# A change to a kernel

A Trainium2 kernel in raw Bass. Each change is traced through the code before it is run; then its result is given, and at the end why.

## The inputs

From the reference program:

~~~python
kernel_name = 'mk_gnn_resnorm_d4_gnn_r32_4f6c92'
~~~

The reference program's inputs, by name, type and shape:

~~~text
x: float32 [50000, 128]
src: int32 [25000]
dst: int32 [25000]
edge_attr_64: float32 [25000, 64]
L0_gnn_W1: float32 [128, 64]
L0_gnn_al1: float32 [4, 16]
L0_gnn_ar1: float32 [4, 16]
L0_gnn_b1: float32 [64]
L0_gnn_W2: float32 [64, 128]
L0_gnn_al2: float32 [1, 128]
L0_gnn_ar2: float32 [1, 128]
L0_gnn_b2: float32 [128]
L1_gnn_W: float32 [128, 128]
L1_gnn_b: float32 [128]
L2_gnn_W1: float32 [192, 128]
L2_gnn_b1: float32 [128]
L2_gnn_W2: float32 [128, 128]
L2_gnn_b2: float32 [128]
L2_gnn_Wm: float32 [128, 128]
L2_gnn_bm: float32 [128]
L2_gnn_Wx: float32 [128, 128]
L2_gnn_bx: float32 [128]
L2_gnn_Ws: float32 [128, 128]
L2_gnn_bs: float32 [128]
L3_gnn_W: float32 [128, 128]
L3_gnn_att: float32 [1, 256]
L3_gnn_bias: float32 [128]
~~~

## The kernel

This version passes the check below. Parts that the changes do not touch are left out, as marked.

~~~python
from contextlib import ExitStack
import concourse.bass as bass
from concourse import mybir
F32 = mybir.dt.float32
BF16 = mybir.dt.bfloat16
I32 = mybir.dt.int32
U32 = mybir.dt.uint32
U8 = mybir.dt.uint8
ALU = mybir.AluOpType
ACT = mybir.ActivationFunctionType
X = mybir.AxisListType.X
P = 128
N, E, F = 50000, 25000, 128
HEADS, HID = 4, 16
HF = HEADS * HID
FW = HF + HEADS
PW = FW + HEADS
HW = HF + 1
EF = 64
GT = 4
GE = GT * P
NG = -(-E // GE)
NT = NG * GT
# ... lines 24 to 26 left out
RING = 4
# ... lines 28 to 42 left out
def program(nc, x, src, dst, ea, W1, al1, ar1, b1, W2, al2, ar2, b2, L1W, L1b,
            M1, m1, M2, m2, Mm, bm, Mx, bx, Ms, bs, W3, att, b4, out):
    def dram(name, shape, dt=F32):
        return nc.dram_tensor(name, shape, dt, kind="Internal").ap()
    hidden_t = dram("hidden_t", (N, HW))
    x1_t = dram("x1_t", (N, F))
    x3_t = dram("x3_t", (N, F))
# ... lines 50 to 55 left out
    with ExitStack() as ctx:
        def sb(name, shape, dt=F32):
            return ctx.enter_context(nc.sbuf_tensor(name, shape, dt))
# ... lines 59 to 62 left out
        before = sb("before", [P, NQ])
        after = sb("after", [P, NQ])
# ... lines 65 to 86 left out
        b1c = sb("b1c", [HF, 4])
# ... lines 88 to 91 left out
        hcol = sb("hcol", [HF, P])
        hconst = sb("hconst", [P, DK, HW])
# ... lines 94 to 110 left out
        endd = sb("endd", [P, 2])
        cont = sb("cont", [P, EP], U8)
        idx = sb("idx", [P, 4, NT + 8], I32)
# ... lines 114 to 120 stand in the diff
            return big[:, start * GE:start * GE + n]
        bload = part(0, 2 * F).rearrange("p (n f) -> p n f", f=F)
        alb = part(1, 2 * F).rearrange("p (n f) -> p n f", f=F)
        e_src, e_dst, e_prev, e_next = (part(2 + n, CH).bitcast(I32) for n in range(4))
# ... lines 125 to 134 left out
        ring = sb("ring", [P, RING, 2, GT, F])
        ringf = ring[:, :, :, :, :].rearrange("p r a t f -> p r a (t f)")
        outr = sb("outr", [P, RING, GT, F])
        outf = outr[:, :, :, :].rearrange("p r t f -> p r (t f)")
# ... lines 139 to 151 left out
        wide = [blocks[n].rearrange("p (h c) -> p h c", h=HEADS) for n in (0, 1, 2, 9, 4, 5, 6)]
# ... lines 153 to 173 left out
        alpha = sb("alpha", [P, NT, HEADS])
        own = sb("own", [P, NT])
        carry = sb("carry", [P, 4, HEADS])
# ... lines 177 to 183 left out
        def S(name):
            return sem_of(shared(name)[0])
        SHARED = {
            "in": (4, {"a": 2 * GT * 16, "c": GT * 16, "e": GT * 16, "g": GT * 16}),
# ... lines 188 to 194 stand in the diff
            "z": (1, {"d": 1, "e": 1, "f": 1, "h": 1}),
            "din": (4, {"n": 32, "m": 32}),
            "var": (1, {"d": 1, "e": 1, "f": 1, "h": 1}),
# ... lines 198 to 204 left out
        def shared(name):
            tag, _, kind = name.partition("_")
            slot = kind[-1] if kind[-1:].isdigit() else ""
            kind = kind[:-1] if slot else kind
# ... lines 209 to 215 stand in the diff
                    return "g_" + kind + slot, start
                start += per * uses
        def wait(eng, name, n):
            sem_name, start = shared(name)
            eng.wait_ge(sem_of(sem_name), n + start)
            if eng is nc.sync and not isinstance(n, int):
                pause(eng)
        def pause(eng):
            pass
        phases = {}
        def arrive(eng):
            phases[eng] = phases.get(eng, 0) + 1
            eng.drain().then_inc(phase, 1)
        def barrier(eng):
            arrive(eng)
            eng.wait_ge(phase, 5 * phases[eng])
        def groups(eng, step):
            for g in range(NG):
                step(g // RING, g % RING)
        def pipeline(eng, stages, between=()):
            least, most = min(lag for lag, _ in stages), max(lag for lag, _ in stages)
            parts = len(between)
            ends = {RING * (1 + (BODIES - 1) * (n + 1) // parts): between[n] for n in range(parts)}
            for g in range(least, NG + most):
                if g in ends:
                    ends[g]()
                for lag, stage in stages:
                    if 0 <= g - lag < NG:
                        stage((g - lag) // RING, (g - lag) % RING)
        def count(eng, name, i, j, lag=0, per=1):
            n = RING * i + j + 1 - lag
            if isinstance(n, int) and n <= 0:
                return
            wait(eng, name, n * per)
        def slot_done(eng, name, i, j, per, lag=0):
            n = i + 1 - lag
            if isinstance(n, int) and n <= 0:
                return
            wait(eng, f"{name}{j}", n * per)
        class Chain:
            def __init__(self, eng, name):
                self.eng, self.sem, self.n, self.base, self.per = eng, S(name), 0, 0, None
# ... lines 258 to 268 left out
            def hold(self):
                self.eng.wait_ge(self.sem, self.base + self.n)
# ... lines 271 to 273 left out
        def four(g):
            return bass.ds(g * GT, GT)
# ... lines 276 to 281 left out
        def prep_sync(sp):
# ... lines 283 to 309 left out
            for to, frm in edges:
                sp.dma_start(to, frm).then_inc(S("edges"), 16)
            for to, frm in loads:
                sp.dma_start(to, frm).then_inc(w, 16)
# ... lines 314 to 332 left out
        def prep_tensor(pe):
# ... lines 334 to 343 left out
            for m in range(6):
                if m % 2 == 0 and m:
                    pe.wait_ge(S("torow"), m)
# ... lines 347 to 350 left out
            pe.wait_ge(S("torow"), 6)
# ... lines 352 to 368 left out
            nc.tensor.matmul(bank[4][:, 0:HW], hcol[:], W2x[:, 0:HW], start=True, stop=True).then_inc(S("hrow0"), 1)
        rowsrc = [cv[:, 0, :], cv[:, 2, :], cv[:, 3, :], cv[:, 4, :], last, cv[:, 5, :]]
        raw4 = [msg[:, 0, n, :] for n in range(4)]
        def prep_vector(v):
# ... lines 373 to 398 left out
            for to, frm in ((penf, keepf), (penb, keepb), (headp, head), (tailp, tail)):
                c.do(v.tensor_scalar(to[:], frm[:], -1.0, BIG, ALU.add, ALU.mult))
# ... lines 401 to 424 left out
            for m in range(6):
                v.wait_ge(S("rowps"), m + 1)
                to = idx[:, m, GT:GT + NT] if m < 4 else (lastR if m == 4 else invR)[:, :]
                to = to.rearrange("p (q r) -> p r q", r=2)
# ... lines 429 to 435 stand in the diff
            for n, to in ((0, W1x[:, HF:FW]), (1, W1r[:])):
                c.link(v.tensor_tensor(tmpw[:, 0:HF], W1x[:, 0:HF], alb[:, 0, n * HF:(n + 1) * HF], ALU.mult))
                c.link(v.tensor_reduce(to, tmpw[:, 0:HF].rearrange("p (h d) -> p h d", h=HEADS), X, ALU.add))
            c.do(v.tensor_copy(W2x[:, 0:HF], ident[0:HF, 0:HF]))
            for n in range(2):
                c.link(v.tensor_tensor(tmpw[0:HF, :], W2_s[0:HF, :], hT[0:HF, 0, n, 0:F], ALU.mult))
                c.link(v.tensor_reduce(W2x[:, HF + n:HF + n + 1], tmpw[0:HF, :], X, ALU.add))
# ... lines 443 to 476 left out
            v.tensor_scalar(hcol[:], ones[0:HF, :], b1c[:, 3:4], None, ALU.mult).then_inc(S("hcol"), 1)
            v.wait_ge(S("hrow0"), 1)
            for n in range(DK):
                c.do(v.tensor_copy(hconst[:, n, :], bank[4][:, 0:HW]))
            c.hold()
        def prep_scalar(a):
# ... lines 483 to 515 stand in the diff
                s = j % 2
                count(v, tag + "_z", i, j)
                for k in range(GT):
                    ins = v.bn_stats(stats[:, k, :], z[:, s, k, :])
                ins.then_inc(S(tag + "_bn"), 1)
            return stage
        def norm_var(v, tag):
            def stage(i, j):
                count(v, tag + "_bn", i, j)
                pause(v)
# ... lines 526 to 529 left out
        def norm_rate(v, tag):
            def stage(i, j):
                count(v, tag + "_sd", i, j)
                count(v, tag + "_row", i, j, 2)
                v.reciprocal(rn[:, j % 2, :, 0], sd[:, 0:GT]).then_inc(S(tag + "_rc"), 1)
            return stage
# ... lines 536 to 542 left out
        def norm_mask(v):
            def stage(i, j):
                s = j % 2
                count(v, "e_rm", i, j)
                v.tensor_tensor(rn[:, s], rn[:, s], lastR[:, four(RING * i + j)].unsqueeze(2).to_broadcast([P, GT, 2]),
# ... lines 548 to 552 left out
        def norm_apply(frm, to, sc):
            for k in range(GT):
                ins = nc.scalar.activation(to[:, k, :], frm[:, k, :], ACT.Identity,
# ... lines 556 to 558 left out
        def softmax_tensor(pe, turn, nh, lg, work, spread):
            ee, fs, bs_ = work[3], work[4], work[5]
            fm, bm_ = work[1], work[2]
            if spread is not None:
                kind = spread[0]
# ... lines 564 to 594 left out
        def softmax_vector(v, turn, nh, work, spread, guard, to):
# ... lines 596 to 607 left out
            if spread is not None:
                kind = spread[0]
# ... lines 610 to 683 left out
        def is_last(i):
            return isinstance(i, int) and i == BODIES
        def dense_load(sp, tag, i, j):
            if not is_last(i):
                sp.dma_start(xin[j], xmain[:, bass.ds((RING * i + j) * DK, DK), :]).then_inc(S(f"{tag}_din{j}"), 32)
# ... lines 689 to 697 left out
        def stat_turn(i, j):
            wait(nc.tensor, f"n_din{j}", 32 * (i + 1))
# ... lines 700 to 715 left out
        def statistics(v):
            def stage(i, j):
                s = j % 2
                cols = bass.ds((RING * i + j) * DK, DK)
                wait(v, f"n_din{j}", 32 * (i + 1))
                count(v, "n_moments", i, j, 1)
                for k in range(DK):
                    ins = v.bn_stats(stats[:, k, :], xin[j][:, k, :])
                ins.then_inc(S("n_seen"), 1)
                count(v, "n_cross", i, j, 2)
                for k in range(DP, DK):
                    for n in range(4):
                        at = (k - DP) * 4 + n
                        ins = v.tensor_tensor_reduce(waste[at // DK][:, at % DK, :], xin[j][:, k, :], biasc[:, n, :],
                                                     1.0 / F, 0.0, ALU.mult, ALU.add, dotv[:, s, k - DP, n:n + 1])
                ins.then_inc(S("n_dotv"), 1)
                count(v, "n_dmm", i, j)
                pause(v)
                v.tensor_copy(cross[:, bass.ds((RING * i + j) * DK, DP), :],
                              bank[4 + s][:, 0:4 * DP].rearrange("p (k n) -> p k n", n=4)).then_inc(S("n_dots"), 1)
                count(v, "n_dotv", i, j)
                pause(v)
                v.tensor_copy(cross[:, bass.ds((RING * i + j) * DK + DP, DK - DP), :], dotv[:, s]) \
                    .then_inc(S("n_cross"), 1)
                count(v, "n_seen", i, j)
                count(v, "n_stat", i, j, 2)
                pause(v)
                for k in range(DK):
                    ins = v.bn_aggr(mv[:, s, k, :], stats[:, k, :])
                ins.then_inc(S("n_moments"), 1)
                count(v, "n_moments", i, j)
                pause(v)
                v.tensor_copy(stat[:, cols, :], mv[:, s]).then_inc(S("n_stat"), 1)
            return stage
        def rates_vector(v):
            c = Chain(v, "rates_dve")
            var, w, r, root = temps
            def layer(n):
                def step():
                    c.hold()
                    c.link(v.scalar_tensor_tensor(var, cross[:, :, n], 2.0, w if n else stat[:, :, 1],
                                                  ALU.mult, ALU.add))
                    v.tensor_scalar(var, var, BB[:, 5 * n:5 * n + 1], None, ALU.add).then_inc(S("rates_var"), 1)
                    v.wait_ge(S("rates_root"), n + 1)
                    here = (rates[:, 0, :], r, rates[:, 3, :], rate4)[n]
                    c.link(v.reciprocal(here, rates[:, 2, :] if n == 1 else root))
                    for m in range(n + 1, 4):
                        c.do(v.scalar_tensor_tensor(cross[:, :, m], cross[:, :, m], BB[:, 4 * n + m:4 * n + m + 1],
                                                    here, ALU.add, ALU.mult))
                    if n < 3:
                        c.link(v.tensor_tensor(w, here, here, ALU.mult))
                        c.do(v.tensor_tensor(w, w, var, ALU.mult))
                    if n == 0:
                        c.do(v.scalar_tensor_tensor(rates[:, 1, :], stat[:, :, 0], -1.0, here, ALU.mult, ALU.mult))
                    if n == 2:
                        c.do(v.tensor_tensor(here, here, r, ALU.mult))
                    c.hold()
                return step
            return [layer(n) for n in range(4)]
        def rates_scalar(a):
            var, root = temps[0], temps[3]
            def layer(n):
                def step():
                    a.wait_ge(S("rates_var"), n + 1)
                    if n == 2:
                        a.wait_ge(S("rates_root"), 2)
                    nc.scalar.activation(rates[:, 2, :] if n == 1 else root, var, ACT.Sqrt, bias=epsc[:]) \
                        .then_inc(S("rates_root"), 1)
# ... lines 784 to 790 left out
        def last_sync(sp, tag):
            def load(i, j):
                count(sp, tag + "_y", i, j, RING)
                main, tail_too = last_columns(x3_t, i, j, tag)
                done = S(f"{tag}_in{j}")
                if tail_too:
                    sp.dma_start(ring[:, j, 1, 0:DTAIL, :], main).then_inc(done, 16)
                    sp.dma_start(ring[0:NTAIL, j, 1, DTAIL, :], x3_t[NJ * P:N, :]).then_inc(done, 16)
                else:
                    sp.dma_start(ring[:, j, 1, :, :], main).then_inc(done, 32)
            def store(i, j):
                count(sp, tag + "_y", i, j)
                main, tail_too = last_columns(out, i, j, tag)
                done = S(f"{tag}_out{j}")
                if tail_too:
                    sp.dma_start(main, y4[j][:, 0:DTAIL, :]).then_inc(done, 16)
                    sp.dma_start(out[NJ * P:N, :], y4[j][0:NTAIL, DTAIL, :]).then_inc(done, 16)
                else:
                    sp.dma_start(main, y4[j]).then_inc(done, 32)
            return load, store
        def last_ended(sp, tag):
            for j in range(RING):
                wait(sp, f"{tag}_out{j}", 32 * (BODIES + (j == 0)))
        def last_sum(v, tag):
            def stage(i, j):
                count(v, tag + "_y", i, j, RING)
                pause(v)
                start = (RING * i + j) * DH + (NG * DH if tag == "q" else 0)
                v.tensor_copy(rate[:, j, 0, 0:DH], rate4[:, bass.ds(start, DH)]).then_inc(S(tag + "_rate"), 1)
                wait(v, f"{tag}_in{j}", 32 * (i + 1))
                v.tensor_tensor(ring[:, j, 1], ring[:, j, 1], biasc[:, 3:4, :].to_broadcast([P, DH, F]), ALU.add) \
                    .then_inc(S(tag + "_s"), 1)
            return stage
        def last_rows(a, tag):
            def stage(i, j):
# ... lines 826 to 828 left out
                for k in range(DH):
                    ins = nc.scalar.activation(y4[j][:, k, :], ring[:, j, 1, k, :], ACT.Copy,
                                               scale=rate[:, j, 0, k:k + 1])
                ins.then_inc(S(tag + "_y"), 1)
            return stage
        def a_pool(pool):
# ... lines 835 to 845 stand in the diff
                if not is_last(i):
                    sp.dma_start(main[:, bass.ds((RING * i + j) * DK, DK), :], hconst[:]).then_inc(S("hfill"), 16)
                else:
                    sp.dma_start(main[:, NJ - DLAST:NJ, :], hconst[:, 0:DLAST, :]).then_inc(S("hfill"), 16)
                    sp.dma_start(hidden_t[NJ * P:N, :], hconst[0:NTAIL, 0, :]).then_inc(S("hfill"), 16)
            pipeline(sp, [(0, stat_load(sp)), (1, fill)])
            sp.wait_ge(S("cont_in"), 16)
            sp.wait_ge(S("hfill"), 16 * (NG + 1))
        def a_tensor(pe):
            def turn(i, j):
                wait(pe, f"a_in{j}", (i + 1) * 2 * GT * 16)
                count(pe, "a_xT", i, j, 1)
                for n in range(2):
                    for c in range(GT):
                        ins = nc.tensor.transpose(bank[2 + n][:, c * P:(c + 1) * P], ring[:, j, n, c, :], ident[:])
# ... lines 861 to 870 left out
            pipeline(pe, [(-1, stat_turn), (0, turn), (-1, stat_products), (0, project)])
        def a_scalar(a):
            def columns(i, j):
                s = j % 2
                slot_done(a, "a_in", i, j, 2 * GT * 16)
                a.dma_start(edge_row(xd_e, RING * i + j), ringf[:, j, 1, :]).then_inc(S(f"a_out{j}"), 16)
                count(a, "a_tr", i, j)
                count(a, "a_mm", i, j, 2)
                for n in range(2):
                    ins = nc.scalar.activation(xT[:, s, n, :], bank[2 + n][:], ACT.Copy)
                ins.then_inc(S("a_xT"), 1)
            def feats(i, j):
                s = j % 2
                count(a, "a_mm", i, j)
                pause(a)
                o = bank[6 + s][:, 0:GT * PW].rearrange("p (c f) -> p c f", f=PW)
                nc.scalar.activation(feat[:, four(RING * i + j), :], o[:, :, 0:FW], ACT.Copy)
                nc.scalar.activation(alpha[:, four(RING * i + j), :], o[:, :, FW:PW], ACT.Copy) \
                    .then_inc(S("a_feat"), 1)
            pipeline(a, [(-1, stat_columns), (0, columns), (0, feats)])
# ... lines 891 to 900 stand in the diff
            return t[bass.ds(g, 1)].rearrange("a p f -> (a p) f")
        def weigh(v, i, j, frm, width, heads, rev=False):
            s = j % 2
            g = RING * i + j
            if rev:
                g = NG - 1 - g
            if frm is None:
                slot_done(v, "h_xs", i, j, 16)
                pause(v)
                rowsv = ring[:, j, 0, :, 0:width]
            else:
                rowsv = frm[:, four(g), 0:width]
            o = msg[:, s, :, 0:width]
            if heads > 1:
                d = width // heads
                return v.tensor_tensor(o.rearrange("p t (h d) -> p t h d", h=heads),
                                       rowsv.rearrange("p t (h d) -> p t h d", h=heads),
                                       alpha[:, four(g), 0:heads].unsqueeze(3).to_broadcast([P, GT, heads, d]),
                                       ALU.mult)
            return v.tensor_tensor(o, rowsv, alpha[:, four(g), 0:1].to_broadcast([P, GT, width]), ALU.mult)
        def next_of(i, j):
            return (i, j + 1) if j + 1 < RING else (i + 1, 0)
        def scan_sum(v, tag, i, j, width, src_ap, dst_t, rev=False, op=None, c=None):
            s = j % 2
            g = RING * i + j
            m = cont[0:width, bass.ds(g * GE, GE)]
            o = dst_t[0:width, s, :]
            start = isinstance(i, int) and i == 0 and j == 0
            ini = 0.0 if start else (dst_t[0:width, 1 - s, 0:1] if rev else dst_t[0:width, 1 - s, GE - 1:GE])
            if rev:
                o, src_ap = o[:, ::-1], src_ap[:, ::-1]
            return v.tensor_tensor_scan(o, m, src_ap, ini, ALU.mult, ALU.add)
        def weighing(v, tag, frm, width, heads, rev=False):
            def stage(i, j):
                count(v, tag + "_tr", i, j, 2)
                pause(v)
                weigh(v, i, j, frm, width, heads, rev).then_inc(S(tag + "_msg"), 1)
            return stage
        def scanning(v, tag, width, rev=False):
            def stage(i, j):
                s = j % 2
                count(v, tag + "_tr", i, j)
                if not (isinstance(i, int) and i == 0 and j == 0):
                    count(v, tag + "_scan", i, j, 1)
                count(v, tag + "_mm", i, j, 2)
# ... lines 946 to 969 stand in the diff
                s = j % 2
                count(pe, tag + "_msg", i, j)
                count(pe, tag + "_scan", i, j, 2)
                pause(pe)
                for c in range(GT):
                    ins = nc.tensor.transpose(bank[s][0:width, c * P:(c + 1) * P], msg[:, s, c, 0:width], ident[:])
                ins.then_inc(S(tag + "_tr"), 1)
            return stage
        def b_tensor(pe):
            def project(i, j):
# ... lines 980 to 982 left out
                for c in range(GT):
                    ins = nc.tensor.matmul(bank[2 + s][:, c * (HF + 2):(c + 1) * (HF + 2)],
                                           hT[0:HF, s, 2, c * P:(c + 1) * P], W2x[:], start=True, stop=True)
                ins.then_inc(S("b_mm"), 1)
            pipeline(pe, [(0, turning(pe, "b", HF)), (1, project)])
        def b_scalar(a):
            def expo(i, j):
                s = j % 2
                count(a, "b_min", i, j)
                nc.scalar.activation(hT[0:HF, s, 1, :], hT[0:HF, s, 1, :], ACT.Exp).then_inc(S("b_exp"), 1)
            def rows(i, j):
                s = j % 2
                count(a, "b_mm", i, j)
                slot_done(a, "b_sc", i, j, GT * 16, 1)
                ps = bank[2 + s][:, 0:GT * (HF + 2)].rearrange("p (c f) -> p c f", f=HF + 2)
                nc.scalar.activation(outr[:, j, :, 0:HW], ps[:, :, 0:HW], ACT.Copy).then_inc(S("b_row"), 1)
                nc.scalar.activation(own[:, four(RING * i + j)], ps[:, :, HW], ACT.Copy).then_inc(S("b_er"), 1)
            pipeline(a, [(0, expo), (1, rows)], rates_scalar(a))
# ... lines 1001 to 1024 stand in the diff
                v.tensor_copy(rate[:, j], rates[:, :, bass.ds((RING * i + j) * DK, DK)]).then_inc(S("m_rate"), 1)
                wait(v, f"m_din{j}", 32 * (i + 1))
                v.tensor_tensor(xin[j], xin[j], spread_bias(0), ALU.add).then_inc(S("m_s1"), 1)
            def middle_sum(i, j):
# ... lines 1029 to 1038 left out
            def middle_rows(i, j):
                s = j % 2
                uses = 2 * i + j // 2
                if not (isinstance(uses, int) and uses == 0):
                    wait(v, f"m_y3_out{s}", 32 * uses)
                count(v, "m_s3", i, j)
# ... lines 1045 to 1051 stand in the diff
            def load(i, j):
                count(sp, "m_y1", i, j, RING)
                dense_load(sp, "m", i, j)
            def store(n, name):
                def stage(i, j):
# ... lines 1057 to 1060 left out
                    done = S(f"m_{name}_out{s}")
                    if not is_last(i):
                        sp.dma_start(mains[n][:, bass.ds((RING * i + j) * DK, DK), :], y[n][s]).then_inc(done, 32)
                    else:
                        sp.dma_start(mains[n][:, NJ - DLAST:NJ, :], y[n][s][:, 0:DLAST, :]).then_inc(done, 16)
                        sp.dma_start(tables[n][NJ * P:N, :], y[n][s][0:NTAIL, DLAST, :]).then_inc(done, 16)
                return stage
            pipeline(sp, [(0, load), (3, store(0, "y1")), (4, store(1, "y3"))])
            for name in ("y1", "y3"):
                for s in range(2):
                    wait(sp, f"m_{name}_out{s}", 32 * len(range(s, NG, 2)))
        def c_scalar(a):
            def copy(i, j):
                slot_done(a, "c_in", i, j, GT * 16)
                pause(a)
                nc.scalar.activation(feat[:, four(RING * i + j), 0:HF], ring[:, j, 0, :, 0:HF], ACT.Copy)
                nc.scalar.activation(logit[:, four(RING * i + j), 0], ring[:, j, 0, :, HF], ACT.Copy) \
                    .then_inc(S("c_copy"), 1)
            def stored(name, i, j):
                uses = 2 * i + j // 2
                if not (isinstance(uses, int) and uses == 0):
                    wait(a, f"m_{name}_out{j % 2}", 32 * uses)
# ... lines 1083 to 1091 left out
            def middle_rows(i, j):
                stored("y3", i, j)
                count(a, "m_s3", i, j)
                for k in range(DH):
                    ins = nc.scalar.activation(y[1][j % 2][:, k, :], s23[:, k, :], ACT.Copy,
# ... lines 1097 to 1109 stand in the diff
                wait(v, f"{tag}_ld{s}", 16 * (2 * i + j // 2 + 1))
                count(v, tag + "_row", i, j, 2)
                v.tensor_tensor(z[:, s], bank[2 + s][:].rearrange("p (t f) -> p t f", f=F), xload[:, s], ALU.add) \
# ... lines 1113 to 1119 stand in the diff
                s = j % 2
                count(pe, tag + "_scan", i, j)
                count(pe, tag + "_z", i, j, 2)
                if b:
                    nc.tensor.matmul(bank[2 + s][:], ones[0:1, 0:P], brow[:], start=True, stop=False)
                k = width if b else width + 1
# ... lines 1126 to 1129 left out
            if not b:
                wait(pe, tag + "_ones", 1)
            pipeline(pe, [(0, turning(pe, tag, width)), (1, project)])
        def attend_scalar(a, tag, stored):
            def step(i, j):
                s = j % 2
                norm_sqrt(a, tag, i, j)
                if stored:
                    last_rows(a, "p")(i, j)
                count(a, tag + "_st", i, j)
                slot_done(a, tag + "_sc", i, j, GT * 16, 1)
                if stored:
# ... lines 1142 to 1154 stand in the diff
            def load(i, j):
                s = j % 2
                g = RING * i + j
                count(sp, tag + used, i, j, 2)
                sp.dma_start(xloadf[:, s, :], edge_row(table, NG - 1 - g if rev else g)) \
                    .then_inc(S(f"{tag}_ld{s}"), 16)
            def rows(i, j):
                g = RING * i + j
                count(sp, tag + "_msg", i, j, RING)
                sp.dma_start(ringf[:, j, 0, :], edge_row(more, NG - 1 - g if rev else g)) \
                    .then_inc(S(f"{tag}_xs{j}"), 16)
            def store(i, j):
                g = RING * i + j
                count(sp, tag + "_row", i, j)
                sp.dma_start(edge_row(to, NG - 1 - g if rev else g), outf[:, j, :]).then_inc(S(f"{tag}_out{j}"), 16)
            if more is None:
                last_load, last_store = last_sync(sp, last)
                pipeline(sp, [(0, load), (0, last_load), (3, last_store), (3, store)])
                last_ended(sp, last)
            else:
                pipeline(sp, [(-1, rows), (1, load)])
            if to is not None:
                for j in range(RING):
                    wait(sp, f"{tag}_out{j}", 16 * (BODIES + (j == 0)))
# ... lines 1179 to 1188 stand in the diff
                slot_done(pe, "e_in", i, j, GT * 16)
                count(pe, "e_scan", i, j, 2)
                for c in range(GT):
                    ins = nc.tensor.transpose(bank[s][:, c * P:(c + 1) * P], ring[:, j, 0, c, :], ident[:])
                ins.then_inc(S("e_tr"), 1)
            def project(i, j):
# ... lines 1195 to 1197 left out
                for c in range(GT):
                    ins = nc.tensor.matmul(bank[2 + s][:, c * F:(c + 1) * F], G[:, s, c * P:(c + 1) * P], L1T[:],
                                           start=True, stop=True)
# ... lines 1201 to 1210 stand in the diff
                count(v, "e_mm", i, j)
                wait(v, f"e_ld{s}", 16 * (2 * i + j // 2 + 1))
                count(v, "e_row", i, j, 2)
                for k in range(GT):
                    ins = v.scalar_tensor_tensor(z[:, s, k, :], bank[2 + s][:, k * F:(k + 1) * F],
                                                 invR[:, bass.ds(g * GT + k, 1)], xload[:, s, k, :],
                                                 ALU.mult, ALU.add)
                ins.then_inc(S("e_zp"), 1)
            def add_bias(i, j):
                s = j % 2
# ... lines 1221 to 1227 stand in the diff
            def step(i, j):
                s = j % 2
                norm_sqrt(a, "e", i, j)
                last_rows(a, "q")(i, j)
                count(a, "e_st", i, j)
                slot_done(a, "e_out", i, j, 16, 1)
                norm_apply(z[:, s], outr[:, j], rn[:, s]).then_inc(S("e_row"), 1)
            groups(a, step)
        eaR = ring[:, 0:2, 1, :, 0:EF]
        def f_sync(sp):
# ... lines 1238 to 1240 left out
            def load(i, j):
                s = j % 2
                g = NG - 1 - (RING * i + j)
                count(sp, "f_tr", i, j, 2)
                sp.dma_start(ring[:, s, 0].rearrange("p t f -> p (t f)"), edge_row(x2_e, g)) \
                    .then_inc(S(f"f_x{s}"), 16)
                if isinstance(i, int) and i == 0 and j == 0:
                    full = (E - (NG - 1) * GE) // P
                    base = (NG - 1) * GE
                    wait(sp, "f_pad", 1)
# ... lines 1251 to 1254 left out
                else:
                    sp.dma_start(eaR[:, s], ea[bass.ds(g * GE, GE), :].rearrange("(c p) f -> p c f", p=P)) \
                        .then_inc(S(f"f_ea{s}"), 32)
            def store(i, j):
                g = NG - 1 - (RING * i + j)
                count(sp, "f_row", i, j)
                sp.dma_start(edge_row(x3_e, g), outf[:, j, :]).then_inc(S(f"f_out{j}"), 16)
            pipeline(sp, [(-1, load), (3, store)])
            for j in range(RING):
                wait(sp, f"f_out{j}", 16 * (BODIES + (j == 0)))
        def f_tensor(pe):
            def turn(i, j):
                s = j % 2
                uses = 2 * i + j // 2 + 1
                wait(pe, f"f_x{s}", 16 * uses)
                wait(pe, f"f_ea{s}", 32 * uses)
# ... lines 1271 to 1309 left out
        def f_scalar(a):
# ... lines 1311 to 1325 left out
            def means(i, j):
                s = j % 2
                g = NG - 1 - (RING * i + j)
                count(a, "f_back", i, j)
                count(a, "f_z", i, j, 2)
                pause(a)
                for c in range(GT):
                    ins = nc.scalar.activation(zA[:, s, c, :], bank[6][:, c * F:(c + 1) * F], ACT.Copy,
                                               scale=invR[:, bass.ds(g * GT + c, 1)])
                ins.then_inc(S("f_zA"), 1)
            def columns(i, j):
                s = j % 2
                count(a, "f_mm2", i, j)
                count(a, "f_back", i, j, 2)
                nc.scalar.activation(aT[:, s, :], bank[4][:], ACT.Copy).then_inc(S("f_aT"), 1)
            def root(i, j):
                norm_sqrt(a, "f", i, j)
            def apply(i, j):
                s = j % 2
                count(a, "f_st", i, j)
                slot_done(a, "f_sc", i, j, GT * 16, 1)
                slot_done(a, "f_out", i, j, 16, 1)
                norm_apply(z[:, s], outr[:, j], rn[:, s]).then_inc(S("f_row"), 1)
# ... lines 1349 to 1358 stand in the diff
                start = isinstance(i, int) and i == 0 and j == 0
                if start:
                    v.wait_ge(S("cont_in"), 32)
# ... lines 1362 to 1365 left out
                m = cont[:, bass.ds((RING * i + j) * GE, GE)]
# ... lines 1367 to 1369 left out
            def penalty(i, j):
                m = cont[:, bass.ds((RING * i + j) * GE, GE)]
                count(v, "f_max", i, j, 2)
                pause(v)
                v.tensor_scalar(neg[:, j % 2, :], m, -1.0, -FAR, ALU.add, ALU.mult).then_inc(S("f_neg"), 1)
            def totals(i, j):
                s = j % 2
                start = isinstance(i, int) and i == 0 and j == 0
# ... lines 1378 to 1388 left out
            def columns(i, j):
                s = j % 2
                count(v, "f_mm2", i, j)
                count(v, "f_back", i, j, 2)
                v.scalar_tensor_tensor(bT2[:, s, :], bank[5][:], m3c[:], X2T[:, j, :], ALU.add, ALU.add) \
                    .then_inc(S("f_bT"), 1)
            def residual(i, j):
# ... lines 1396 to 1401 left out
            pipeline(v, [(3, scale), (-1, spread), (0, penalty), (0, totals), (2, residual), (2, norm_stats(v, "f")),
                         (2, norm_var(v, "f")), (1, columns)])
        def g_pool(pool):
# ... lines 1405 to 1423 stand in the diff
                    for k in range(GT):
                        frm = ring[:, j, 0, k, :] if n else xload[:, s, k, :]
                        c.do(v.tensor_tensor_reduce(msg[:, n, k, :], frm, attb[:, n, :], 1.0, 0.0, ALU.mult, ALU.add,
                                                    dots[:, k, n:n + 1]))
                c.hold()
                pause(v)
                v.tensor_copy(own[:, four(g)], dots[:, 0:GT, 0])
                v.tensor_copy(logit[:, four(g), 0], dots[:, 0:GT, 1]).then_inc(S("g_dot"), 1)
                count(v, "g_dot", i, j)
            groups(v, step)
        def g_sync(sp):
# ... lines 1435 to 1439 left out
            def step(i, j):
                if not is_last(i):
                    load(*next_of(i, j))
                slot_done(sp, "g_in", i, j, GT * 16)
                sp.dma_start(edge_row(xs_e, RING * i + j), ringf[:, j, 0, :]).then_inc(S(f"g_out{j}"), 16)
            groups(sp, step)
            for j in range(RING):
                wait(sp, f"g_out{j}", 16 * (BODIES + (j == 0)))
# ... lines 1448 to 1467 left out
            linear_sync(sp, "h", x3_e, None, True, "_z", xs_e)
            barrier(sp)
        @block.gpsimd
        def _(pool):
            prep_pool(pool)
            arrive(pool)
            a_pool(pool)
            barrier(pool)
            b_pool(pool)
            barrier(pool)
# ... lines 1478 to 1492 stand in the diff
            prep_tensor(pe)
            barrier(pe)
            a_tensor(pe)
            barrier(pe)
            softmax_tensor(pe, 0, HEADS, feat[:, :, HF:FW], wide, None)
# ... lines 1498 to 1502 left out
            attend_tensor(pe, "d", HF, W2_s, 0)
# ... lines 1504 to 1513 left out
        def _(a):
# ... lines 1515 to 1518 left out
            softmax_scalar(a, 0, HEADS, wide)
# ... lines 1520 to 1536 left out
        def _(v):
# ... lines 1538 to 1541 left out
            softmax_vector(v, 0, HEADS, wide, None, None, alpha[:, :, 0:HEADS])
            b_vector(v)
            barrier(v)
            c_vector(v)
# ... lines 1546 to 1552 stand in the diff
            f_vector(v)
            barrier(v)
# ... lines 1555 to 1561 stand in the diff
        'L2_gnn_b2', 'L2_gnn_Wm', 'L2_gnn_bm', 'L2_gnn_Wx', 'L2_gnn_bx', 'L2_gnn_Ws', 'L2_gnn_bs', 'L3_gnn_W',
        'L3_gnn_att', 'L3_gnn_bias']
def kernel(**inputs):
# ... lines 1565 to 1570 left out
    for name in _INS:
        a = _np.ascontiguousarray(inputs[name])
        arrays[f"in_{name}_dram"] = a
        args.append(nc.dram_tensor(f"in_{name}_dram", a.shape, _mybir.dt.from_np(a.dtype), kind="ExternalInput").ap())
    args.append(nc.dram_tensor("out_0_dram", (N, F), _mybir.dt.float32, kind="ExternalOutput").ap())
# ... lines 1576 to 1578 left out
~~~

## The check

Each version is built for the chip and then run in the instruction-level simulator with its race detector on. The run must end, and the outputs must be finite and agree with the reference within bounds. A version can fail by a data race, a semaphore race, a deadlock, NaN or inf, wrong values, a read of memory that it has not written, or a refusal by the build. The simulator fills memory that was never written with NaN and refuses most reads of bytes that still belong to an earlier tile.

## Change 1, to the kernel above

~~~diff
--- before.py
+++ after.py
@@ -114,7 +114,6 @@
         SRC, DST, LAST, FIRST = range(4)
         lastR = sb("lastR", [P, NT])
         invR = sb("invR", [P, NT])
-        ixr = sb("ixr", [P, RING, 2, GT], I32)
         big = sb("big", [P, NT * FW + 2 * GE])
         feat = big[:, 0:NT * FW].rearrange("p (t f) -> p t f", f=FW)
         def part(start, n):
@@ -188,7 +187,6 @@
             "out": (4, {"a": 16, "d": 16, "e": 16, "f": 16, "g": 16}),
             "sc": (4, {"b": GT * 16, "d": GT * 16, "f": GT * 16, "h": GT * 16}),
             "ld": (2, {"d": 16, "e": 16, "g": 16, "h": 16}),
-            "ix": (1, {"a": 2, "b": 1, "c": 1, "d": 1, "e": 1, "f": 1, "g": 1, "h": 1}),
             "tr": (1, {"a": 1, "b": 1, "d": 1, "e": 1, "f": 1, "h": 1}),
             "scan": (1, {"b": 1, "d": 1, "e": 1, "h": 1}),
             "mm": (1, {"a": 1, "b": 1, "d": 1, "e": 1, "h": 1}),
@@ -209,7 +207,7 @@
             ways, users = SHARED.get(kind, (0, {}))
             if tag not in users or bool(slot) != (ways > 1):
                 return name, 0
-            uses = len(range(int(slot), NG, ways)) if slot else NG + (kind == "ix")
+            uses = len(range(int(slot), NG, ways)) if slot else NG
             start = 0
             for t, per in users.items():
                 if t == tag:
@@ -429,7 +427,6 @@
                 v.tensor_copy(to, bank[m % 2][:, 0:2 * P].rearrange("p (r q) -> p r q", r=2)[:, :, 0:NQ]) \
                     .then_inc(S("torow"), 1)
             v.wait_ge(S("torow"), 6)
-            index_first(v, "a_ix", (SRC, DST))
             v.memset(ones[:], 1.0)
             v.memset(epsc[:], EPS)
             v.wait_ge(S("weights"), 16 * LOADS)
@@ -483,33 +480,18 @@
             a.wait_ge(S("b1min"), 1)
             nc.scalar.activation(b1c[:, 3:4], b1c[:, 1:2], ACT.Exp).then_inc(S("b1exp"), 1)
         LOADS = 26
-        def index_columns(v, name, kinds, gathered, per, i, j, rev=False):
-            s = (j + 2) % RING
-            uses = i if j < 2 else i + 1
-            if not (isinstance(uses, int) and uses == 0):
-                wait(v, f"{gathered}{s}", uses * per)
-                pause(v)
-            g = RING * i + j + 2
-            if rev:
-                g = NG - 1 - g
-            for n, kind in enumerate(kinds):
-                v.tensor_copy(ixr[:, s, n, :], idx[:, kind, four(g + 1)]).then_inc(S(name), 1)
-        def index_first(v, name, kinds, rev=False):
-            for s in range(2):
-                g = NG - 1 - s if rev else s
-                for n, kind in enumerate(kinds):
-                    v.tensor_copy(ixr[:, s, n, :], idx[:, kind, four(g + 1)]).then_inc(S(name), 1)
-        def indices(eng, name, kinds, i, j):
-            wait(eng, name, (RING * i + j + 1) * kinds)
-        def gather(pool, to, table, s, n, done):
+        def at_tiles(step):
+            for g in range(NG):
+                step(g // RING, g % RING)
+        def gather(pool, to, table, kind, g, done):
             for c in range(GT):
                 nc.gpsimd.indirect_dma_start(
-                    to(c), None, table, bass.IndirectOffsetOnAxis(ap=ixr[:, s, n, c:c + 1].bitcast(U32), axis=0)
+                    to(c), None, table, bass.IndirectOffsetOnAxis(ap=idx[:, kind, (g + 1) * GT + c:(g + 1) * GT + c + 1].bitcast(U32), axis=0)
                 ).then_inc(done, 16)
-        def scatter(pool, frm, table, s, n, done):
+        def scatter(pool, frm, table, kind, g, done):
             for c in range(GT):
                 nc.gpsimd.indirect_dma_start(
-                    table, bass.IndirectOffsetOnAxis(ap=ixr[:, s, n, c:c + 1].bitcast(U32), axis=0), frm(c), None,
+                    table, bass.IndirectOffsetOnAxis(ap=idx[:, kind, (g + 1) * GT + c:(g + 1) * GT + c + 1].bitcast(U32), axis=0), frm(c), None,
                     bounds_check=N - 1, oob_is_err=False).then_inc(done, 16)
         def norm_stats(v, tag):
             def stage(i, j):
@@ -835,11 +817,9 @@
             def step(i, j):
                 count(pool, "a_tr", i, j, RING)
                 slot_done(pool, "a_out", i, j, 16, 1)
-                indices(pool, "a_ix", 2, i, j)
-                pause(pool)
-                gather(pool, lambda c: ring[:, j, 0, c, :], x, j, 0, S(f"a_in{j}"))
-                gather(pool, lambda c: ring[:, j, 1, c, :], x, j, 1, S(f"a_in{j}"))
-            groups(pool, step)
+                gather(pool, lambda c: ring[:, j, 0, c, :], x, SRC, RING * i + j, S(f"a_in{j}"))
+                gather(pool, lambda c: ring[:, j, 1, c, :], x, DST, RING * i + j, S(f"a_in{j}"))
+            at_tiles(step)
         def a_sync(sp):
             main = hidden_t[0:NJ * P, :].rearrange("(p j) f -> p j f", p=P)
             def fill(i, j):
@@ -891,10 +871,7 @@
             for j in range(RING):
                 wait(a, f"a_out{j}", 16 * (BODIES + (j == 0)))
         def a_vector(v):
-            def columns(i, j):
-                if not is_last(i):
-                    index_columns(v, "a_ix", (SRC, DST), "a_in", 2 * GT * 16, i, j)
-            pipeline(v, [(0, columns), (0, statistics(v))])
+            pipeline(v, [(0, statistics(v))])
             wait(v, "a_feat", NG)
             v.tensor_tensor(feat[:, :, HF:FW], feat[:, :, HF:FW], alpha[:], ALU.add)
         def edge_row(t, g):
@@ -946,24 +923,19 @@
                 scan_sum(v, tag, i, j, width, bank[s][0:width, :], G, rev).then_inc(S(tag + "_scan"), 1)
             return stage
         def b_vector(v):
-            index_first(v, "b_ix", (LAST,))
             def split(i, j):
                 s = j % 2
                 count(v, "b_scan", i, j)
                 v.tensor_scalar(hT[0:HF, s, 0, :], G[0:HF, s, :], b1c[:, 0:1], 0.0, ALU.add, ALU.max)
                 v.tensor_scalar(hT[0:HF, s, 1, :], G[0:HF, s, :], b1c[:, 0:1], 0.0, ALU.add, ALU.min) \
                     .then_inc(S("b_min"), 1)
-            def columns(i, j):
-                if not is_last(i):
-                    index_columns(v, "b_ix", (LAST,), "b_sc", GT * 16, i, j)
             def join(i, j):
                 s = j % 2
                 count(v, "b_mm", i, j, 2)
                 count(v, "b_exp", i, j)
                 v.scalar_tensor_tensor(hT[0:HF, s, 2, :], hT[0:HF, s, 1, :], -1.0, hT[0:HF, s, 0, :],
                                        ALU.add, ALU.add).then_inc(S("b_h"), 1)
-            pipeline(v, [(-1, weighing(v, "b", feat, HF, HEADS)), (1, join), (0, scanning(v, "b", HF)), (0, split),
-                         (2, columns)],
+            pipeline(v, [(-1, weighing(v, "b", feat, HF, HEADS)), (1, join), (0, scanning(v, "b", HF)), (0, split)],
                      rates_vector(v))
         def turning(pe, tag, width):
             def stage(i, j):
@@ -1001,24 +973,16 @@
         def b_pool(pool):
             def step(i, j):
                 count(pool, "b_row", i, j)
-                indices(pool, "b_ix", 1, i, j)
-                pause(pool)
-                scatter(pool, lambda c: outr[:, j, c, 0:HW], hidden_t, j, 0, S(f"b_sc{j}"))
-            groups(pool, step)
+                scatter(pool, lambda c: outr[:, j, c, 0:HW], hidden_t, LAST, RING * i + j, S(f"b_sc{j}"))
+            at_tiles(step)
             for j in range(RING):
                 wait(pool, f"b_sc{j}", GT * 16 * (BODIES + (j == 0)))
         def c_pool(pool):
             def step(i, j):
                 count(pool, "c_copy", i, j, RING)
-                indices(pool, "c_ix", 1, i, j)
-                pause(pool)
-                gather(pool, lambda c: ring[:, j, 0, c, 0:HW], hidden_t, j, 0, S(f"c_in{j}"))
-            groups(pool, step)
+                gather(pool, lambda c: ring[:, j, 0, c, 0:HW], hidden_t, SRC, RING * i + j, S(f"c_in{j}"))
+            at_tiles(step)
         def c_vector(v):
-            index_first(v, "c_ix", (SRC,))
-            def columns(i, j):
-                if not is_last(i):
-                    index_columns(v, "c_ix", (SRC,), "c_in", GT * 16, i, j)
             def first_sum(i, j):
                 count(v, "m_y3", i, j, RING)
                 pause(v)
@@ -1045,7 +1009,7 @@
                 v.tensor_tensor(y[1][s][:, DH:DK, :], s23[:, DH:DK, :],
                                 rate[:, j, 3, DH:DK].unsqueeze(2).to_broadcast([P, DK - DH, F]), ALU.mult) \
                     .then_inc(S("m_y3b"), 1)
-            pipeline(v, [(0, columns), (1, middle_sum), (-1, first_sum), (1, middle_rows)])
+            pipeline(v, [(1, middle_sum), (-1, first_sum), (1, middle_rows)])
         def spread_bias(n):
             return biasc[:, n:n + 1, :].to_broadcast([P, DK, F])
         def c_sync(sp):
@@ -1097,13 +1061,9 @@
                                                scale=rate[:, j, 3, k:k + 1])
                 ins.then_inc(S("m_y3"), 1)
             pipeline(a, [(0, first_rows), (0, copy), (1, middle_rows)])
-        def attend_vector(v, tag, frm, width, kind, rev):
-            index_first(v, tag + "_ix", (kind,), rev)
+        def attend_vector(v, tag, frm, width, rev):
             if width < P:
                 v.memset(G[width:width + 1, :, :], 1.0).then_inc(S(tag + "_ones"), 1)
-            def columns(i, j):
-                if not is_last(i):
-                    index_columns(v, tag + "_ix", (kind,), tag + "_sc", GT * 16, i, j, rev)
             def residual(i, j):
                 s = j % 2
                 count(v, tag + "_mm", i, j)
@@ -1113,7 +1073,7 @@
                     .then_inc(S(tag + "_z"), 1)
             pipeline(v, [(0, scanning(v, tag, width, rev)), (2, norm_rate(v, tag)),
                          (-1, weighing(v, tag, frm, width, 1, rev)), (2, norm_shift(v, tag)), (1, residual),
-                         (2, columns), (1, norm_stats(v, tag))] +
+                         (1, norm_stats(v, tag))] +
                      ([(0, last_sum(v, "p"))] if tag == "d" else []) + [(1, norm_var(v, tag))])
         def attend_tensor(pe, tag, width, W, b):
             def project(i, j):
@@ -1142,13 +1102,12 @@
                     slot_done(a, tag + "_out", i, j, 16, 1)
                 norm_apply(z[:, s], outr[:, j], rn[:, s]).then_inc(S(tag + "_row"), 1)
             groups(a, step)
-        def attend_pool(pool, tag, table):
+        def attend_pool(pool, tag, table, kind, rev):
             def step(i, j):
+                g = RING * i + j
                 count(pool, tag + "_row", i, j)
-                indices(pool, tag + "_ix", 1, i, j)
-                pause(pool)
-                scatter(pool, lambda c: outr[:, j, c, :], table, j, 0, S(f"{tag}_sc{j}"))
-            groups(pool, step)
+                scatter(pool, lambda c: outr[:, j, c, :], table, kind, NG - 1 - g if rev else g, S(f"{tag}_sc{j}"))
+            at_tiles(step)
             for j in range(RING):
                 wait(pool, f"{tag}_sc{j}", GT * 16 * (BODIES + (j == 0)))
         def linear_sync(sp, tag, table, to, rev, used, more=None, last=None):
@@ -1179,10 +1138,8 @@
         def e_pool(pool):
             def step(i, j):
                 count(pool, "e_tr", i, j, RING)
-                indices(pool, "e_ix", 1, i, j)
-                pause(pool)
-                gather(pool, lambda c: ring[:, j, 0, c, :], x1_t, j, 0, S(f"e_in{j}"))
-            groups(pool, step)
+                gather(pool, lambda c: ring[:, j, 0, c, :], x1_t, SRC, RING * i + j, S(f"e_in{j}"))
+            at_tiles(step)
         def e_tensor(pe):
             def turn(i, j):
                 s = j % 2
@@ -1201,10 +1158,6 @@
                 ins.then_inc(S("e_mm"), 1)
             pipeline(pe, [(0, turn), (1, project)])
         def e_vector(v):
-            index_first(v, "e_ix", (SRC,))
-            def columns(i, j):
-                if not is_last(i):
-                    index_columns(v, "e_ix", (SRC,), "e_in", GT * 16, i, j)
             def residual(i, j):
                 s = j % 2
                 g = RING * i + j
@@ -1221,7 +1174,7 @@
                 count(v, "e_zp", i, j)
                 v.tensor_tensor(z[:, s], z[:, s], bias[:, 1:2, :].to_broadcast([P, GT, F]), ALU.add) \
                     .then_inc(S("e_z"), 1)
-            pipeline(v, [(0, columns), (0, scanning(v, "e", P)), (2, norm_rate(v, "e")), (1, residual),
+            pipeline(v, [(0, scanning(v, "e", P)), (2, norm_rate(v, "e")), (1, residual),
                          (2, norm_shift(v, "e", True)), (1, add_bias), (2, norm_mask(v)), (1, norm_stats(v, "e")),
                          (0, last_sum(v, "q")), (1, norm_var(v, "e"))])
         def e_scalar(a):
@@ -1349,10 +1302,7 @@
             pipeline(a, [(0, relu), (-1, edges), (3, apply), (0, message), (2, means), (1, columns), (2, root)])
         def f_vector(v):
             v.memset(eaR[:, 0], 0.0).then_inc(S("f_pad"), 1)
-            index_first(v, "f_ix", (FIRST,), True)
             def scale(i, j):
-                if not is_last(i):
-                    index_columns(v, "f_ix", (FIRST,), "f_sc", GT * 16, i, j, True)
                 norm_rate(v, "f")(i, j)
                 norm_shift(v, "f")(i, j)
             def spread(i, j):
@@ -1405,19 +1355,14 @@
             def step(i, j):
                 slot_done(pool, "g_out", i, j, 16, 1)
                 count(pool, "g_dot", i, j, RING)
-                indices(pool, "g_ix", 1, i, j)
-                pause(pool)
-                gather(pool, lambda c: ring[:, j, 0, c, :], x3_t, j, 0, S(f"g_in{j}"))
-            groups(pool, step)
+                gather(pool, lambda c: ring[:, j, 0, c, :], x3_t, SRC, RING * i + j, S(f"g_in{j}"))
+            at_tiles(step)
         def g_vector(v):
             c = Chain(v, "g_dve")
-            index_first(v, "g_ix", (SRC,))
             def step(i, j):
                 s = j % 2
                 g = RING * i + j
                 c.at(i, j)
-                if not is_last(i):
-                    index_columns(v, "g_ix", (SRC,), "g_in", GT * 16, i, j)
                 wait(v, f"g_ld{s}", 16 * (2 * i + j // 2 + 1))
                 slot_done(v, "g_in", i, j, GT * 16)
                 for n in range(2):
@@ -1478,15 +1423,15 @@
             c_pool(pool)
             barrier(pool)
             barrier(pool)
-            attend_pool(pool, "d", x1_t)
+            attend_pool(pool, "d", x1_t, LAST, False)
             barrier(pool)
             e_pool(pool)
             barrier(pool)
-            attend_pool(pool, "f", x3_t)
+            attend_pool(pool, "f", x3_t, FIRST, True)
             barrier(pool)
             g_pool(pool)
             barrier(pool)
-            attend_pool(pool, "h", out)
+            attend_pool(pool, "h", out, FIRST, True)
             barrier(pool)
         @block.tensor
         def _(pe):
@@ -1546,7 +1491,7 @@
             barrier(v)
             softmax_vector(v, 1, 1, slim, (last,), None, alpha[:, :, 0:1])
             barrier(v)
-            attend_vector(v, "d", feat, HF, LAST, False)
+            attend_vector(v, "d", feat, HF, False)
             barrier(v)
             e_vector(v)
             barrier(v)
@@ -1555,7 +1500,7 @@
             g_vector(v)
             barrier(v)
             softmax_vector(v, 2, 1, slim, (first,), 1e-16, alpha[:, :, 0:1])
-            attend_vector(v, "h", None, P, FIRST, True)
+            attend_vector(v, "h", None, P, True)
             barrier(v)
 _INS = ['x', 'src', 'dst', 'edge_attr_64', 'L0_gnn_W1', 'L0_gnn_al1', 'L0_gnn_ar1', 'L0_gnn_b1', 'L0_gnn_W2',
         'L0_gnn_al2', 'L0_gnn_ar2', 'L0_gnn_b2', 'L1_gnn_W', 'L1_gnn_b', 'L2_gnn_W1', 'L2_gnn_b1', 'L2_gnn_W2',
~~~

### Trace

1. Hunks in order.
- Buffer `ixr` [P, RING, 2, GT] is deleted.
- SHARED loses `"ix"`, and `uses` loses its `+ (kind == "ix")`.
- Vector prep loses `index_first(v, "a_ix", (SRC, DST))`.
- `index_columns`, `index_first` and `indices` go and `at_tiles` comes. `gather` and `scatter` read `idx[:, kind, (g + 1) * GT + c]` directly.
- `a_pool`, `b_pool`, `c_pool`, `attend_pool`, `e_pool` and `g_pool` lose `indices(...)` and its wait on the `_ix` semaphore, and pass `kind` and `g`.
- `a_vector`, `b_vector`, `c_vector`, `attend_vector`, `e_vector`, `f_vector` and `g_vector` lose their column copies and the waits inside them on `a_in`, `b_sc` and so on.
- Call sites of `attend_pool` and `attend_vector` change arguments.

2. Index ranges. NG = ceil(25000/512) = 49 and NT = 196. `idx` holds NT + 8 = 204 columns per kind. For g = 0 the columns are 4..7, for g = 24 they are 100..103, and for g = 48 they are 196..199. The vector writes `idx[:, m, GT:GT + NT]`, which is 4..199. Every column used lies inside that range, for reversed order too (48 down to 0). The old `four(g + 1)` gives the same columns, so the values match once written.

3. Reversal and kinds. Old d used LAST forward, and the new call is `attend_pool(pool, "d", x1_t, LAST, False)`. Old f and h used FIRST with rev True, and the new calls agree. a uses SRC and DST, while c, e and g use SRC, and b uses LAST. This closes on the call sites.

4. Operand form. The offset operand is still a [P, 1] int32 column bitcast to U32 in SBUF; only its row pitch differs. Its start is a multiple of 4 bytes. SBUF use falls.

5. Shared semaphores. Does removing `"ix"` shift another range? `start += per * uses` runs within one kind only. For "in", "out", "sc" and "ld" `slot` is set, so `uses` is unchanged; for "tr", "scan" and "mm" it stays NG. All printed users of `_ix` are gone. Closed.

6. Pipelines. In `b_vector` the largest lag drops from 2 to 1, so g runs -1..49. With BODIES = 12 (NG = 4·12 + 1), the four between steps fall at g = 12, 24, 36 and 48, all reached. `a_vector` has one stage with lag 0, so g = 0..48. `attend_vector` still has lag 2 from `norm_rate`. No stage is lost.

7. Slot reuse. Does a removed vector wait protect data? `index_columns` waited on `a_in` or `b_sc` only so that `ixr` could be overwritten. The gather into `ring` is held by `count(pool, "a_tr", i, j, RING)` and `slot_done(pool, "a_out", i, j, 16, 1)`. For g = 4 these ask for one a_tr and one a_out0 completion. The scatter from `outr` is held against overwrite by `slot_done(a, tag + "_sc", i, j, GT * 16, 1)`. `idx` itself is not overwritten in any printed line after prep. Closed for data buffers.

8. Producer of `idx` against the phases after the first barrier. In b, c, d, e, f, g and h the pool has passed `barrier(pool)`, whose `eng.wait_ge(phase, 5 * phases[eng])` needs the vector's drained arrival. The vector's `idx` copies precede that arrival. Those phases are ordered.

9. Phase a is different. The pool block reads:
`prep_pool(pool)`, `arrive(pool)`, `a_pool(pool)`.
`arrive` does `eng.drain().then_inc(phase, 1)` and contains no wait. The tensor block uses `barrier(pe)` at that place; the pool does not. So no phase wait orders the pool's first gathers after the vector's prep.

10. First trips of `a_pool`. At g = 0, i = 0 and j = 0, `count(pool, "a_tr", 0, 0, RING)` has n = 0 + 0 + 1 - 4 = -3 and returns. `slot_done(pool, "a_out", 0, 0, 16, 1)` has n = 0 + 1 - 1 = 0 and returns. The next instruction issued is the indirect DMA whose offset is `idx[:, 0, 4:5]`. For g = 1, 2 and 3 n is -2, -1 and 0, so 4 · 8 = 32 gathers are issued with no wait at all. They read columns 4..19 of SRC and DST.

11. Who writes those bytes? The vector does `v.wait_ge(S("rowps"), m + 1)` and then copies from `bank[m % 2]` into `idx[:, m, GT:GT + NT]`, incrementing `torow`. That follows the edge loads and the TensorE work that feeds `rowps`. In the old code the chain was torow → `v.wait_ge(S("torow"), 6)` → `index_first` incrementing `a_ix` → `wait(eng, name, ...)` on the pool before the gather. The wait for g = 0 was a_ix ≥ 2. Both ends are deleted and nothing printed replaces them.

12. Can something else order it? The body of `prep_pool` is left out, so a wait on `torow` there cannot be excluded. The printed waits on `torow` are on `pe` and `v` only, and the printed `arrive` without wait fits a pool that relied on `a_ix`. The Trainium skill's architecture page says engines have their own instruction streams and synchronize only through semaphores, so textual order of the blocks gives nothing.

13. Later trips. At g = 4 the pool waits for a_tr ≥ 1. TensorE produces that in `a_tensor`, after `barrier(pe)`, which includes the vector's arrival. From g = 4 on, `idx` is ordered. The exposure is exactly the first four groups, 32 DMAs.

14. Form of the failure. The DMA reads of `idx` columns 4..19 and the vector's `tensor_copy` writes of them have no semaphore path between them. If the pool runs ahead, the offsets may be never-written bytes, giving an uninitialised read or an out-of-range row. Whether those columns were filled earlier is in lines left out; the old code did read the pads 0..3 and 200..203, so some fill of `idx` exists, of unknown extent. The unordered pair exists whatever the timing.

15. A secondary effect: the gathers also write `ring` slots 0..3 during prep, earlier than before. Whether prep scratch aliases `ring` lies in lines left out.

16. Weighing. Index values, semaphore ranges, pipelines and the later phases close. The remaining fault is that `a_pool` issues its first 32 gathers after `arrive(pool)` alone, unordered with the vector's writes of `idx`. The forecast is a data race on `idx`, with an uninitialised or out-of-range index read as the nearest alternative, and a pass only if unseen `prep_pool` waits for `torow`.

Verdict before the run: it fails with a data race (chance of passing: 12 in 100).

### Result

The version failed with a data race.

~~~text
RaceCondition: Single-core race (core 0)
READ(idx) without proper synchronization with prior op WRITE(idx) which is DVE instruction #6, but this READ is only synchronized with DVE instructions through #0.
Prior Instruction I-18949 : DVE Memset out=[dt.int32@idx_set:[[816, 128], [1, 816]]] mode=Const constant=0  update:S[prep_dve]++1
Current Instruction I-2093 :  PL DMACopy out=[dt.float32@ring_set:[[4096, 128], [1, 128]]] in=[dt.float32@in_x_dram_set:[[128, 50000], [1, 128]], dt.uint32@idx_set+4:[[816, 128], [1, 1]], R[Pool_last_index_2091]] queue=qPoolDynamic mode=Copy oob_is_err=True cce_op=AluOpType.bypass single_packet=False ant_dge_precooked=False  update:S[g_in0]+=16
~~~

## Trying a fix

Steps 9 to 11 found this fault: the Pool DMACopy reads `idx` at offset 4, the first SRC column, synchronized only through DVE #0, while DVE #6, the memset of `idx`, is unordered. `a_pool` needs `torow` at 6, which follows the filling copies; later phases have the barrier.

~~~diff
--- before.py
+++ after.py
@@ -820,4 +820,5 @@
                 gather(pool, lambda c: ring[:, j, 0, c, :], x, SRC, RING * i + j, S(f"a_in{j}"))
                 gather(pool, lambda c: ring[:, j, 1, c, :], x, DST, RING * i + j, S(f"a_in{j}"))
+            pool.wait_ge(S("torow"), 6)
             at_tiles(step)
         def a_sync(sp):
~~~

The six copies into `idx`, `lastR` and `invR` raise `torow` to 6 and come after the memset, so one wait orders every gather after them. No printed line raises `torow` further, and TensorE and the vector make the same wait without needing anything that the pool issues after it, so no cycle appears. The old `a_ix` chain started at the same point. The remaining risk is a second race that a removed vector wait had covered in left-out lines. Chance of passing: 88 in 100.

The patched version passed the check.

The run confirms that the race is gone and that none hid behind it; the patched version was not run on a chip. The patch cures the fault but adds more order than needed. "`a_pool` needs `torow` at 6" is too strong: phase a reads SRC and DST, filled by m = 0 and 1, so as far as `idx` goes 2 covers both (whether left-out prep lines use `ring` after that point cannot be seen). The first gathers also wait for four later copies that they do not read. The line that places the memset before the copies is left out, but a memset of all of `idx` after them would clear the indices, and both the starting version and the patched one pass.

## Why change 1 failed

The rule that decides the case is that engines synchronise only through semaphores, from the Trainium skill's architecture page. Before the change, the Pool engine's wait on `a_ix` protected the first offset reads, since the vector raised `a_ix` only after `torow` had reached 6.

A chip could be harmed: without that order, gathers could take zeros or stale words as row numbers (not run).

The trace in hindsight. The forecast was right. Steps 9 to 11 decided it. The message names the whole-tile memset as the earlier write, where steps 11 and 14 named the `tensor_copy` that carries the indices; both are unordered. It settles step 12, since the unseen `prep_pool` gives no order past DVE #0, and step 14, since a memset covers all of `idx`. Step 15 rested on left-out lines; the patched version starts the gathers behind `torow` 6, as the old chain did, and the checker found no conflict on `ring`.

To carry over. When a staging copy and its semaphore are removed so that a consumer reads the source tile directly, check what orders the consumer's first trips after the source's writer, especially where the phase starts with `arrive` rather than `barrier` and the ring guards return at once.
